# A change to a kernel

A Trainium2 kernel in raw Bass. Each change is traced through the code before it is run; then its result is given, and at the end why.

## The inputs

From the reference program:

~~~python
kernel_name = 'mk_vit_tower_postln_d4_tok_img768_r4_2fa9ba'
~~~

The reference program's inputs, by name, type and shape:

~~~text
x: float32 [64, 3, 96, 96]
L0_tok_W_proj: float32 [192, 768]
L0_tok_b_proj: float32 [192]
L0_attn_W_up: float32 [192, 576]
L0_attn_conv_w: float32 [288, 1, 4]
L0_attn_conv_b: float32 [288]
L0_attn_Wq: float32 [288, 288]
L0_attn_Wk: float32 [288, 288]
L0_attn_Wv: float32 [288, 288]
L0_attn_Wi: float32 [864, 8]
L0_attn_bi: float32 [8]
L0_attn_Wf: float32 [864, 8]
L0_attn_bf: float32 [8]
L0_attn_norm_w: float32 [288]
L0_attn_skip: float32 []
L0_attn_W_down: float32 [288, 192]
L0_ffn_w_in: float32 [1024, 192]
L0_ffn_g_in: float32 [192]
L0_ffn_w_out: float32 [192, 512]
L0_ffn_g_out: float32 [512]
L1_attn_w_qkv: float32 [576, 192]
L1_attn_b_qkv: float32 [576]
L1_attn_w_proj: float32 [192, 192]
L1_attn_b_proj: float32 [192]
L1_attn_projection: float32 [64, 16]
L1_ffn_ln1_g: float32 [192]
L1_ffn_ln1_b: float32 [192]
L1_ffn_qkv_w: float32 [192, 576]
L1_ffn_qkv_b: float32 [576]
L1_ffn_proj_w: float32 [192, 192]
L1_ffn_proj_b: float32 [192]
L1_ffn_ln2_g: float32 [192]
L1_ffn_ln2_b: float32 [192]
L1_ffn_gate_w: float32 [192, 8]
L1_ffn_w1: float32 [8, 192, 768]
L1_ffn_b1: float32 [8, 768]
L1_ffn_w2: float32 [8, 768, 192]
L1_ffn_b2: float32 [8, 192]
L2_attn_W_mem: float32 [192, 204]
L2_attn_conv_k: float32 [4, 1, 204]
L2_attn_W_q: float32 [192, 768]
L2_attn_theta_d_raw: float32 [1, 1, 12, 16, 4]
L2_attn_decay_slopes: float32 [12]
L2_attn_score_scale: float32 [12]
L2_attn_tanh_scale: float32 [12]
L2_attn_W_re: float32 [12, 16, 96]
L2_attn_W_im: float32 [12, 16, 96]
L2_attn_norm_scale: float32 [1, 1, 12, 16]
L2_attn_gate_W: float32 [192, 12]
L2_attn_gate_b: float32 [12]
L2_attn_skip_down_W: float32 [192, 48]
L2_attn_skip_up_W: float32 [48, 1152]
L2_attn_highway_scale: float32 [1, 1, 12, 1]
L2_attn_out_W: float32 [576, 192]
L2_ffn_gate_w: float32 [16, 192]
L2_ffn_shared_wg: float32 [2, 192, 768]
L2_ffn_shared_wu: float32 [2, 192, 768]
L2_ffn_shared_wd: float32 [2, 768, 192]
L2_ffn_wg: float32 [16, 192, 768]
L2_ffn_wu: float32 [16, 192, 768]
L2_ffn_wd: float32 [16, 768, 192]
L3_attn_w_in: float32 [576, 192]
L3_attn_w_out: float32 [192, 192]
L3_ffn_router_w: float32 [192, 8]
L3_ffn_wi: float32 [8, 192, 768]
L3_ffn_wo: float32 [8, 768, 192]
~~~

## The kernel

This version passes the check below. Parts that the changes do not touch are left out, as marked.

~~~python
from contextlib import ExitStack
import concourse.bass as bass
from concourse import mybir
F32 = mybir.dt.float32
BF16 = mybir.dt.bfloat16
ALU = mybir.AluOpType
ACT = mybir.ActivationFunctionType
AX = mybir.AxisListType.X
AXY = mybir.AxisListType.XY
D = 192
CH = 96
IMG = 36
T = 3 * IMG
NT = 22
G = 2
NP = NT // G
C = G * T
BIG = 1e30
LN_EPS = 1e-5
# ... lines 20 to 22 left out
WAY = 4
ROUND = 12582912.0
class Lane:
    def __init__(self, eng, chain, it):
        self.eng, self.chain, self.n, self.it = eng, chain, 0, it
        self.now = eng.snap(it + 1)
    def need(self, *sems):
        for s in sems:
            self.eng.wait_ge(s, self.now)
    def then(self, ins, sem=None):
        if sem is None:
            self.n += 1
            ins.then_inc(self.chain, 1)
            self.eng.wait_ge(self.chain, self.n)
        else:
            ins.then_inc(sem, 1)
            self.eng.wait_ge(sem, self.now)
    def end(self):
        if self.n:
            self.eng.sem_clear(self.chain)
            self.n = 0
class Stage:
    def __init__(self, nc, name, cst):
        self.nc, self.name, self.ctx = nc, name, ExitStack()
        self.psum, self.bank, self.cst = cst.get("psum"), 0, cst
        self.own, self.before = [], cst.get("semaphores", [])
# ... lines 49 to 54 left out
    def sb(self, name, shape, dt=F32):
        return self.ctx.enter_context(self.nc.sbuf_tensor(f"{self.name}_{name}", shape, dt))
    def ps(self, shape):
        size = 1
        for n in shape[1:]:
            size *= n
        banks = self.psum[:, self.bank:self.bank + size // 512, :].rearrange("p a n -> p (a n)")
        self.bank += size // 512
        assert self.bank <= 8
        if len(shape) == 3:
            return banks.rearrange("p (a b) -> p a b", b=shape[2])
        return banks.rearrange("p (a b c) -> p a b c", b=shape[2], c=shape[3])
# ... lines 67 to 73 left out
    def sems(self, *names):
        return [self.sem(n) for n in names]
    def load_ahead(self, sp):
        for dst, src in self.cst["coming"]:
# ... lines 78 to 80 left out
    def arrived(self, sp, sem):
        sp.wait_ge(self.cst["came"], self.cst["came_count"])
        sp.sem_inc(sem, 1)
class Ahead:
    def __init__(self, nc, A, cst, plans):
        self.nc, self.ctx, self.cst = nc, ExitStack(), cst
        self.A, self.plans = A, plans
# ... lines 88 to 98 left out
    def sb(self, name, shape, dt=F32):
        return self.ctx.enter_context(self.nc.sbuf_tensor(f"ahead_{self.key}_{name}", shape, dt))
def bcast(ap, n):
    return bass.AP(tensor=ap.tensor, offset=ap.offset, ap=[[0, n]] + list(ap.ap))
def credit(eng, *sems):
    for s in sems:
        eng.sem_inc(s, 1)
def fetch(pool, h, hx, it, done, fetched):
    pool.wait_ge(done, it + 1)
    pool.tensor_copy(hx[:], h[:, bass.ds(it * G, G), :]).then_inc(fetched, 1)
# ... lines 109 to 113 left out
def turn_tile(pe, out, hx, u, ident):
    for c in range(2):
        last = pe.transpose(out[0:CH, u, c * T:(c + 1) * T], hx[:, u, c * CH:(c + 1) * CH], ident[0:T, 0:T])
    return last
# ... lines 118 to 121 left out
def polish(dve, then, r, v, tmp):
    then(dve.tensor_tensor(tmp, r, r, ALU.mult))
    then(dve.tensor_tensor(tmp, tmp, v, ALU.mult))
    then(dve.tensor_scalar(tmp, tmp, -0.5, 1.5, ALU.mult, ALU.add))
    then(dve.tensor_tensor(r, r, tmp, ALU.mult))
class Norm:
    def __init__(self, S, h, hx):
        self.h, self.hx, self.count = h, hx, NP + 1
# ... lines 130 to 135 stand in the diff
        L.then(dve.tensor_tensor(self.h[:, bass.ds(L.it * G, G), :], (x or self.hx)[:], y, ALU.add))
        L.end()
        for u in range(G):
            t = bass.ds(L.it * G + u, 1)
            ins = dve.bn_stats(self.st[:, t, :].rearrange("p a n -> p (a n)"), self.h[:, t, :].rearrange("p a n -> p (a n)"))
        ins.then_inc(self.done, 1)
    def finish_vector(self, dve, eps=LN_EPS):
        dve.wait_ge(self.done, self.count)
        for t in range(NT):
            ins = dve.bn_aggr(self.mv[:, t, :], self.st[:, t, :])
# ... lines 146 to 160 stand in the diff
        self.now, self.last = eng.snap(it * G + u + 1), None
    def settle(self):
        if self.last:
            self.eng.wait_ge(*self.last)
            self.last = None
def step(lanes, make, sem=None, need=()):
    for L in lanes:
        L.need(*need)
        L.settle()
        ins = make(L.u)
# ... lines 171 to 177 left out
class TileNorm(Norm):
# ... lines 179 to 181 left out
    def add(self, L, y, x=None):
        dve, u = L.eng, L.u
        t = bass.ds(L.it * G + u, 1)
        ht = self.h[:, t, :].rearrange("p a n -> p (a n)")
        L.then(dve.tensor_tensor(ht, ht if x is None else x[:, u, :], y, ALU.add))
        L.end()
        dve.bn_stats(self.st[:, t, :].rearrange("p a n -> p (a n)"), ht).then_inc(self.done, 1)
def fetch_tile(pool, h, hx, it, u, done, fetched):
    pool.wait_ge(done, it * G + u + 1)
    pool.tensor_copy(hx[:, u, :], h[:, bass.ds(it * G + u, 1), :].rearrange("p a n -> p (a n)")).then_inc(fetched, 1)
def fetch_tiles(pool, h, hx, read, fetched):
    for u in range(G):
        pool.tensor_copy(hx[:, u, :], h[:, u, :]).then_inc(fetched, 1)
    with pool.Fori(1, NP) as it:
        for u in range(G):
            for r in read:
                pool.wait_ge(r, it * G + (u + 1 - G))
            pool.tensor_copy(hx[:, u, :], h[:, bass.ds(it * G + u, 1), :].rearrange("p a n -> p (a n)")).then_inc(fetched, 1)
def load(sp, sem, pairs):
    for dst, src in pairs:
        sp.dma_start(dst, src).then_inc(sem, 16)
    sp.wait_ge(sem, 16 * len(pairs))
def stage_tok(nc, A, h, cst):
    K = 768 // 128
    with Stage(nc, "tok", cst) as S:
# ... lines 207 to 209 left out
        py = S.ps([128, 4, 512])
        s_w, s_x0, s_x1, s_y, s_h = S.sems("w", "x0", "x1", "y", "h")
        half = NT // 2
# ... lines 213 to 240 left out
def weights_mlstm(S, A):
    NH, DH, INNER, MC = 8, 36, 288, 3
# ... lines 243 to 246 left out
    wv = S.sb("wv", [CH, MC, INNER])
# ... lines 248 to 262 left out
    bufs = (wup, wq, wk, wv, wqT, wkT, wvT, wgq, wgk, wgv, wd, cw, cb, nw, skip, bif, first0, firstneg, negsel)
# ... lines 264 to 280 left out
def stage_mlstm(nc, A, h, cst):
    NH, DH, INNER, MC = 8, 36, 288, 3
    QS = DH ** -0.5
    ident, cmask = cst["ident"], cst["cmask"]
    with Stage(nc, "ml", cst) as S:
        (wup, wq, wk, wv, wqT, wkT, wvT, wgq, wgk, wgv, wd, cw, cb, nw, skip, bif, first0, firstneg, negsel) = cst["ahead"]["ml"]
        wg = S.sb("wg", [CH, 2, MC, 64])
        maskb = S.sb("maskb", [T, 4, T], BF16)
        identb = S.sb("identb", [T, T], BF16)
        hx = S.sb("hx", [T, G, D])
        hT = S.sb("hT", [CH, G, 2, T])
# ... lines 292 to 295 left out
        vs = S.sb("vs", [T, G, NH, DH + 1])
# ... lines 297 to 305 left out
        sm = S.sb("sm", [T, G, 4, NH])
        y = S.sb("y", [CH, G, MC, T])
        norm = TileNorm(S, h, hx)
        P0, P1, P2, P3 = [S.ps([128, G, 512]) for i in range(4)]
# ... lines 310 to 312 left out
        s_act, s_dve = S.sems("act0", "act1"), S.sems("dve0", "dve1")
        def cut(P, u, n, width, rows=CH):
            return P[0:rows, u, 0:n * width].rearrange("p (m n) -> p m n", n=width)
# ... lines 316 to 322 left out
                def scores(it, a, u):
                    if a:
                        pe.wait_ge(c_c, it * 4 + u + 1)
                    pe.matmul(P0[0:T, u, 0:4 * T], identb[:], maskb[:].rearrange("p h n -> p (h n)"), start=True, stop=True)
                    for i in range(4):
                        pe.matmul(cut(P0, u, 4, T, T)[:, i, :], negsel[:, 2 * i + a, :], gf[:, u, 3, :],
                                  start=False, stop=True, skip_group_check=True)
                    p = 64 * a
                    for i in range(4):
                        ins = pe.matmul(cut(P2, u, 4, T, T)[:, i, :], kT[p:p + 64, u, i, :], qT[p:p + 64, u, i, :],
                                        start=True, stop=True)
                    ins.then_inc(p_ld, 1)
# ... lines 335 to 544 left out
def stage_bitffn(nc, A, h, cst):
    FF = 512
    BF = mybir.dt.bfloat16
# ... lines 548 to 558 left out
        hx = S.sb("hx", [T, G, D])
        xn = S.sb("xn", [T, G, D])
# ... lines 561 to 569 left out
        P0, P1, P2, P3 = [S.ps([128, 2, 512]) for i in range(4)]
# ... lines 571 to 573 left out
        s_dve = S.sems("dve0", "dve1")
# ... lines 575 to 653 left out
                def then(ins):
                    nonlocal n
                    n += 1
                    ins.then_inc(w_dve, 1)
                    dve.wait_ge(w_dve, n)
                then(dve.tensor_copy(idb[:], cst["ident"][0:T, 0:T]))
# ... lines 660 to 703 left out
def weights_performer(S, A):
    NH, DH, M, QG = 12, 16, 64, 4
    wqk = S.sb("wqk", [CH, 2, 768])
    bqk = S.sb("bqk", [128, 6])
    wv = S.sb("wv", [CH, 2, D])
    bv = S.sb("bv", [T, D])
    wo = S.sb("wo", [CH, 2, D])
    bo = S.sb("bo", [T, D])
    proj = S.sb("proj", [128, 128])
    bufs = (wqk, bqk, wv, bv, wo, bo, proj)
# ... lines 714 to 718 left out
def stage_performer(nc, A, h, cst):
    NH, DH, M, QG = 12, 16, 64, 4
    ident, same = cst["ident"], cst["same"]
    with Stage(nc, "pf", cst) as S:
        (wqk, bqk, wv, bv, wo, bo, proj) = cst["ahead"]["pf"]
        hx = S.sb("hx", [T, G, D])
        hb = S.sb("hb", [T, G, D])
        hT = S.sb("hT", [CH, G, 2, T])
        qk = S.sb("qk", [128, G, 6, T])
        fq = S.sb("fq", [128, G, 6, T])
        fk = S.sb("fk", [128, G, 6, T])
        vs = S.sb("vs", [T, G, NH, DH + 1])
        aa = S.sb("aa", [T, G, 2, 3, T])
        rs = S.sb("rs", [T, G, NH])
        on = S.sb("on", [T, G, D])
        oT = S.sb("oT", [CH, G, 2, T])
        norm = TileNorm(S, h, hx)
        P0, P1, P2, P3 = [S.ps([128, G, 512]) for i in range(4)]
# ... lines 737 to 739 left out
        s_act, s_dve = S.sems("act0", "act1"), S.sems("dve0", "dve1")
        NG = 4
        def cut(P, u, n, rows=T):
            return P[0:rows, u, 0:n * T].rearrange("p (m n) -> p m n", n=T)
        def heads(g):
            return [2 * (3 * (g // 2) + i) + g % 2 for i in range(3)]
        def at(it, g, u):
            return it * (NG * G) + (g * G + u + 1)
        with nc.Block() as block:
# ... lines 749 to 815 left out
            def _(act):
                act.wait_ge(s_w, 1)
                with act.Fori(0, NP) as it:
# ... lines 819 to 822 left out
                    for u, L in enumerate(lanes):
                        L.need(p_qkv)
                        for m in range(3):
                            ins = act.activation(qk[:, u, 3 + m, :], cut(P1, u, 3, 128)[:, m, :], ACT.Identity,
                                                 bias=bqk[:, 3 + m:4 + m], scale=1.0)
# ... lines 828 to 841 left out
            def _(dve):
# ... lines 843 to 845 left out
                with dve.Fori(0, NP) as it:
# ... lines 847 to 870 left out
                    for u, L in enumerate(lanes):
                        dve.wait_ge(p_o, at(it, NG - 1, u))
# ... lines 873 to 880 left out
class Moments:
    def __init__(self, S, name, src, mv):
        self.src, self.mv = src, mv
        self.st = S.sb(name + "_st", [T, NT, 6])
        self.vt = S.sb(name + "_vt", [T, 2, NT])
        self.seen, self.var, self.root, self.ready = S.sems(*(f"{name}_{n}" for n in ("seen", "var", "root", "ready")))
    def look(self, dve, t):
        ins = dve.bn_stats(self.st[:, t, :], self.src[:, t, :])
        if t == NT - 1:
            ins.then_inc(self.seen, 1)
    def vector(self, dve, eps=LN_EPS, looked=False):
# ... lines 892 to 899 left out
        dve.tensor_scalar(self.vt[:, 0], self.mv[:, :, 1], eps, None, ALU.add).then_inc(self.var, 1)
        dve.wait_ge(self.root, 1)
        K = Chain(dve, self.ready)
        K.then(dve.reciprocal(self.mv[:, :, 1], self.mv[:, :, 1]))
        polish(dve, K.then, self.mv[:, :, 1], self.vt[:, 0], self.vt[:, 1])
    def scalar(self, act):
        act.wait_ge(self.var, 1)
        act.activation(self.mv[:, :, 1], self.vt[:, 0], ACT.Sqrt).then_inc(self.root, 1)
def normed_tile(L, out, x, mv, g, b, ready):
    dve, u = L.eng, L.u
    t = bass.ds(L.it * G + u, 1)
    L.then(dve.tensor_scalar(out[:, u, :], x[:, u, :], mv[:, t, 0:1].rearrange("p a b -> p (a b)"),
                             mv[:, t, 1:2].rearrange("p a b -> p (a b)"), ALU.subtract, ALU.mult))
# ... lines 913 to 1110 stand in the diff
        ident, side, mv, picks, gates, xT = [cst[k] for k in ("ident", "side", "mv", "picks", "gates", "xT")]
        gelu = kind == "gelu"
        with Stage(nc, "rt_" + kind, cst) as S:
            wg = S.sb("wg", [128, 2, E])
            iota = S.sb("iota", [T, 16])
            hx = S.sb("hx", [T, G, D])
            hT = S.sb("hT", [128, G, 2, T])
# ... lines 1118 to 1122 left out
            gb = S.sb("gb", [T, NT, E])
            if gelu:
                xn = S.sb("xn", [T, G, D])
                lg = S.sb("lg", [T, D])
                lb = S.sb("lb", [T, D])
                b2 = S.sb("b2", [8, D])
                gT = S.sb("gT", [8, 2, 4 * T])
            else:
                xn = hx
            P0, P1, P2, P3 = [S.ps([128, 2, 512]) for i in range(4)]
            (s_w, s_hx, s_done, c_xn, p_T, c_T, c_xT, p_l, v, c_d, c_e, c_g, p_g, c_gT, p_b, c_b) = S.sems(
                *"w hx done c_xn p_T c_T c_xT p_l v c_d c_e c_g p_g c_gT p_b c_b".split())
            s_dve = S.sems("dve0", "dve1")
# ... lines 1136 to 1274 left out
def make_dispatch(kind):
    E, TOP = {"gelu": (8, 2), "swiglu": (16, 2), "relu": (8, 1)}[kind]
# ... lines 1277 to 1279 left out
        rows = cst["side"] if kind == "gelu" else h
        with Stage(nc, "dp_" + kind, cst) as S:
            iota = S.sb("iota", [T, 16])
            before = S.sb("before", [T, T])
# ... lines 1284 to 1288 left out
            end = S.sb("end", [T, E + 1])
# ... lines 1290 to 1355 left out
            got = S.sb("got", [T, WAY, 2, D])
            s_got = cst["got"]
            got_before = cst.setdefault("got_before", [0] * WAY)
            s_add, s_shared = S.sems("add", "shared")
# ... lines 1360 to 1379 left out
                        dve.tensor_tensor(h[:], h[:], cst["side"][:], ALU.add).then_inc(s_shared, 1)
# ... lines 1381 to 1391 left out
                        dve.tensor_scalar(h[:, t, :], h[:, t, :], cst["mv"][:, t, 0:1], cst["mv"][:, t, 1:2], ALU.subtract, ALU.mult)
    return stage_combine
DEEP = 3
def down_width(kind):
    return 6 * D + (6 if kind == "gelu" else 0)
def make_resident(kind):
    E = {"gelu": 8, "swiglu": 16, "relu": 8}[kind]
# ... lines 1399 to 1402 left out
def make_blocks(kind):
# ... lines 1404 to 1408 left out
    E = {"gelu": 8, "swiglu": 16, "relu": 8}[kind]
# ... lines 1410 to 1416 left out
        ident, owner = cst["ident"], cst["owner"]
# ... lines 1418 to 1473 left out
                    def turn(n):
                        pe.wait_ge(s_x[n % DEEP], arrivals(n))
                        if n >= 2:
                            pe.wait_ge(c_T, n - 1)
                        x = xr[:, n % DEEP]
                        pe.transpose(tp[:, n % 2, 0:BLOCK], x[:, 0:128], ident[:])
                        pe.transpose(tp[:, n % 2, BLOCK:2 * BLOCK], x[:, 64:192], ident[:]).then_inc(p_T, 1)
# ... lines 1481 to 1547 left out
                    def turned(n):
                        dve.wait_ge(p_T, n + 1)
                        if n >= 2:
                            dve.wait_ge(s_up, HALF * (n - 1))
                        dve.tensor_copy(xt[:, n % 2].rearrange("p k n -> p (k n)"), tp[:, n % 2, 0:2 * BLOCK]).then_inc(c_T, 1)
# ... lines 1553 to 1579 left out
    xT, side = cst["xT"], cst["side"]
# ... lines 1581 to 1587 left out
        s_w = S.sems("w0", "w1")
# ... lines 1589 to 1670 left out
class Chain:
    def __init__(self, eng, sem, n=0):
        self.eng, self.sem, self.n = eng, sem, n
    def then(self, ins):
        self.n += 1
        ins.then_inc(self.sem, 1)
        self.eng.wait_ge(self.sem, self.n)
def weights_spectral(S, A):
    NH, DH, M, NM, KQ = 12, 16, 4, 204, 6
    F = D * M
# ... lines 1681 to 1690 left out
    wo = S.sb("wo", [CH, 6, D])
# ... lines 1692 to 1699 left out
    bufs = (wm, ck, wq, wg, wsd, wsu, hws, wbd, wo, tri, ta, slope, dist, ssc, tsc, nsc, gbi)
# ... lines 1701 to 1713 left out
    NH, DH, M, NM, KQ = 12, 16, 4, 204, 6
    F = D * M
    DSW, HV, LAT = 96, 48, 48
    TH_MIN, TH_MAX = 0.001, 3.0
    ident = cst["ident"]
    with Stage(nc, "sp", cst) as S:
        (wm, ck, wq, wg, wsd, wsu, hws, wbd, wo, tri, ta, slope, dist, ssc, tsc, nsc, gbi) = cst["ahead"]["sp"]
# ... lines 1721 to 1725 left out
        hx = S.sb("hx", [T, G, D])
# ... lines 1727 to 1740 left out
        oT = S.sb("oT", [128, G, 3, T])
# ... lines 1742 to 1745 left out
        P = [S.ps([128, 4, 512]) for u in range(G)]
# ... lines 1747 to 1749 left out
        s_a, s_dve = S.sems("act0", "act1"), S.sems("dve0", "dve1")
        def cut(u, bank, n, rows):
            return P[u][0:rows, bank, 0:n * T].rearrange("p (m n) -> p m n", n=T)
# ... lines 1753 to 1967 left out
def stage_quantised(nc, A, h, cst):
    NH, DH, TT = 12, 16, NT * T
    BF = mybir.dt.bfloat16
    RMAX = bass.bass_isa.ReduceOp.max
    ident, side = cst["ident"], cst["side"]
    with Stage(nc, "qa", cst) as S:
        wi = S.sb("wi", [CH, 2, 960])
        wo = S.sb("wo", [CH, 2, D])
# ... lines 1976 to 1979 left out
        qk = S.sb("qk", [128, 6, TT])
        E = S.sb("E", [T, NT, 432])
        vb = S.sb("vb", [T, NT, D], BF)
        hx = S.sb("hx", [T, G, D])
        hT = S.sb("hT", [CH, G, 2, T])
# ... lines 1985 to 1988 left out
        mx = S.sb("mx", [T, G, NH])
        p3 = S.sb("spread", [T, G, NH, 3, IMG], BF)
        pT = S.sb("pT", [T, G, 2, 4, T], BF)
# ... lines 1992 to 2006 left out
        end = Moments(S, "end", h, cst["mv"])
        READY_W, READY_P, READY_X = range(1, 4)
        s_dve = S.sems("dve0", "dve1")
        s_tm = S.sem("tm")
        tm = S.sb("tm", [128, 3, NT])
        def cut(P, u, n, rows=T):
            return P[0:rows, u, 0:n * T].rearrange("p (m n) -> p m n", n=T)
# ... lines 2014 to 2017 left out
        with nc.Block() as block:
# ... lines 2019 to 2154 left out
            def _(dve):
# ... lines 2156 to 2204 left out
                with dve.Fori(0, NP) as it:
                    lanes = [TileLane(dve, s_dve[u], it, u) for u in range(G)]
                    src = [qk[:, :, columns(it, u)] for u in range(G)]
# ... lines 2208 to 2304 left out
                dve.sem_inc(s_max, 1)
# ... lines 2306 to 2310 left out
                    dve.tensor_scalar(h[:, t, :], h[:, t, :], cst["mv"][:, t, 0:1], cst["mv"][:, t, 1:2], ALU.subtract, ALU.mult)
# ... lines 2312 to 2320 left out
def run_part(nc, A, h, cst, part):
    ahead, stages = part
# ... lines 2323 to 2328 left out
def tower(nc, A, out, h_in=None):
    cst = {}
    with Stage(nc, "tower", cst) as S:
        cst["semaphores"] = []
        h = S.sb("h", [T, NT, D])
        cst |= {"ident": S.sb("ident", [128, 128]), "cmask": S.sb("cmask", [T, 4, T]), "same": S.sb("same", [T, 4, T]),
               "smask": S.sb("smask", [T, 4, T])}
        loaded = ["ident", "cmask", "same", "smask"]
        cst["psum"] = S.ctx.enter_context(nc.psum_tensor("psum", [128, 8, 512], F32))
        cst["side"] = S.sb("side", [T, NT, D])
        cst["xs"] = nc.dram_tensor("rows_in", (MAXB * BLOCK, D), F32, kind="Internal").ap()
        cst["ys"] = nc.dram_tensor("rows_out", (MAXB * BLOCK, D), F32, kind="Internal").ap()
        cst["slots"] = S.sb("slots", [T, 2, NT], mybir.dt.uint32)
        cst["owner"] = S.sb("owner", [1, MAXB], mybir.dt.int32)
        cst["picks"] = S.sb("picks", [T, NT, 2])
# ... lines 2344 to 2349 stand in the diff
        cst["came"], cst["came_count"] = S.sem("came"), 0
        cst["got"] = S.sems(*(f"got{i}" for i in range(WAY)))
        cst["semaphores"] = []
        with nc.Block() as block:
# ... lines 2354 to 2357 left out
            def _(sp):
                sp.wait_ge(s_z, 1)
                sp.dma_start(cst["xs"].rearrange("(a p) n -> p a n", p=128),
                             zeros[:].unsqueeze(1).broadcast_to([128, MAXB * BLOCK // 128, D])).then_inc(s_clean, 16)
# ... lines 2362 to 2377 left out
def spread(w, axis, width, to):
    import numpy as np
    w = np.moveaxis(np.asarray(w), axis, -1)
    g = w.reshape(w.shape[:-1] + (-1, width))
    out = np.zeros(g.shape[:-1] + (to,), np.float32)
    out[..., :width] = g
    return np.moveaxis(out.reshape(w.shape[:-1] + (-1,)), -1, axis)
def layout(I):
    import numpy as np
    A = {}
# ... lines 2388 to 2393 left out
    same = n[:, None] // IMG == n[None, :] // IMG
# ... lines 2395 to 2421 left out
    w, b = np.asarray(I["L1_attn_w_qkv"]).T, np.asarray(I["L1_attn_b_qkv"])
    A["pf_wqk"] = spread(w[:, 0:384], 1, 16, 32)
    A["pf_bqk"] = spread(b[0:384], 0, 16, 32).reshape(6, 128).T
    A["pf_wv"], A["pf_bv"] = w[:, 384:], b[384:]
    A["pf_wo"], A["pf_bo"] = I["L1_attn_w_proj"].T, I["L1_attn_b_proj"]
    pr = np.zeros((128, 128), np.float32)
    for i in range(4):
        pr[32 * i:32 * i + 16, i % 2 * 64:i % 2 * 64 + 64] = I["L1_attn_projection"].T
# ... lines 2430 to 2440 stand in the diff
        w = np.asarray(w)
        return w.reshape(len(w), 6, 128, D).transpose(0, 2, 1, 3).reshape(len(w), 128, -1)
    def packed(*parts):
        parts = [np.asarray(p) for p in parts]
        if len(parts) == 2:
            sides = [p.reshape(len(p), D, 6, 128) for p in parts]
# ... lines 2447 to 2491 left out
    A = {k: nc.dram_tensor("in_" + k, v.shape, F32, kind="ExternalInput").ap() for k, v in arrays.items()}
# ... lines 2493 to 2497 left out
~~~

## The check

Each version is built for the chip and then run in the instruction-level simulator with its race detector on. The run must end, and the outputs must be finite and agree with the reference within bounds. A version can fail by a data race, a semaphore race, a deadlock, NaN or inf, wrong values, a read of memory that it has not written, or a refusal by the build. The simulator fills memory that was never written with NaN and refuses most reads of bytes that still belong to an earlier tile.

## Change 1, to the kernel above

~~~diff
--- before.py
+++ after.py
@@ -130,6 +130,7 @@
         self.st = S.sb("nst", [T, NT, 6])
         self.mv = S.sb("nmv", [T, NT, 2])
         self.vt = S.sb("nvt", [T, 2, NT])
+        self.var_out, self.r = S.cst["hvar"], S.cst["hr"]
         self.done, self.var, self.root, self.inv = S.sems("n_done", "n_var", "n_root", "n_inv")
     def add(self, L, y, x=None):
         dve = L.eng
@@ -146,15 +147,16 @@
         ins.then_inc(self.inv, 1)
         dve.wait_ge(self.inv, 1)
         dve.tensor_scalar(self.vt[:, 0], self.mv[:, :, 1], eps, None, ALU.add).then_inc(self.var, 1)
+        dve.tensor_copy(self.var_out[:], self.mv[:, :, 1])
         dve.wait_ge(self.root, 1)
         K = Chain(dve, self.inv, 1)
-        K.then(dve.reciprocal(self.mv[:, :, 1], self.mv[:, :, 1]))
-        polish(dve, K.then, self.mv[:, :, 1], self.vt[:, 0], self.vt[:, 1])
+        K.then(dve.reciprocal(self.r[:], self.r[:]))
+        polish(dve, K.then, self.r[:], self.vt[:, 0], self.vt[:, 1])
         for t in range(NT):
-            ins = dve.tensor_scalar(self.h[:, t, :], self.h[:, t, :], self.mv[:, t, 0:1], self.mv[:, t, 1:2], ALU.subtract, ALU.mult)
+            ins = dve.tensor_scalar(self.h[:, t, :], self.h[:, t, :], self.mv[:, t, 0:1], self.r[:, t:t + 1], ALU.subtract, ALU.mult)
     def finish_scalar(self, act):
         act.wait_ge(self.var, 1)
-        act.activation(self.mv[:, :, 1], self.vt[:, 0], ACT.Sqrt).then_inc(self.root, 1)
+        act.activation(self.r[:], self.vt[:, 0], ACT.Sqrt).then_inc(self.root, 1)
 class TileLane(Lane):
     def __init__(self, eng, chain, it, u):
         self.eng, self.chain, self.n, self.it, self.u = eng, chain, 0, it, u
@@ -913,198 +915,308 @@
     L.then(dve.tensor_tensor(out[:, u], out[:, u], g[:], ALU.mult))
     L.then(dve.tensor_tensor(out[:, u], out[:, u], b[:], ALU.add), ready)
 def weights_attention(S, A):
-    NH, DH = 12, 16
-    NG = 4
-    wqk = S.sb("wqk", [CH, 2, 768])
-    bqk = S.sb("bqk", [128, 6])
-    wv = S.sb("wv", [CH, 2, D])
-    bv = S.sb("bv", [T, D])
-    wo = S.sb("wo", [CH, 2, D])
-    bo = S.sb("bo", [T, D])
-    lg = S.sb("lg", [T, D])
-    lb = S.sb("lb", [T, D])
-    bufs = (wqk, bqk, wv, bv, wo, bo, lg, lb)
+    wqk = S.sb("wqk", [CH + 1, 2, 2 * D])
+    wv = S.sb("wv", [CH + 1, 2, D])
+    wo = S.sb("wo", [CH + 1, 2, D])
+    lg = S.sb("lg", [CH, 2])
+    lb = S.sb("lb", [CH, 2])
+    kmask = S.sb("kmask", [CH, 2])
+    bufs = (wqk, wv, wo, lg, lb, kmask)
     return bufs, [
-        (wqk[:], A["at_wqk"].rearrange("(k p) n -> p k n", p=CH)), (bqk[:], A["at_bqk"]),
-        (wv[:], A["at_wv"].rearrange("(k p) n -> p k n", p=CH)), (bv[:], bcast(A["at_bv"], T)),
-        (wo[:], A["at_wo"].rearrange("(k p) n -> p k n", p=CH)), (bo[:], bcast(A["at_bo"], T)),
-        (lg[:], bcast(A["at_g"], T)), (lb[:], bcast(A["at_b"], T))]
+        (wqk[0:CH], A["at_wqk"].rearrange("(k p) n -> p k n", p=CH)), (wqk[CH:CH + 1, 1], A["at_bqk"]),
+        (wv[0:CH], A["at_wv"].rearrange("(k p) n -> p k n", p=CH)), (wv[CH:CH + 1, 1], A["at_bv"]),
+        (wo[0:CH], A["at_wo"].rearrange("(k p) n -> p k n", p=CH)), (wo[CH:CH + 1, 1], A["at_bo"]),
+        (lg[:], A["at_g"]), (lb[:], A["at_b"]), (kmask[:], A["kmask"])]
 def stage_attention(nc, A, h, cst):
-    NH, DH = 12, 16
+    NH, DH, GR = 12, 16, 3
     ident, smask, side = cst["ident"], cst["smask"], cst["side"]
-    NG = 4
     with Stage(nc, "at", cst) as S:
-        (wqk, bqk, wv, bv, wo, bo, lg, lb) = cst["ahead"]["at"]
-        mv = S.sb("mv", [T, NT, 2])
-        hx = S.sb("hx", [T, G, D])
-        hb = S.sb("hb", [T, G, D])
-        xn = S.sb("xn", [T, G, D])
-        hT = S.sb("hT", [CH, G, 2, T])
-        qk = S.sb("qk", [128, G, 6, T])
-        vs = S.sb("vs", [T, G, NH, DH])
-        sm = S.sb("sm", [T, G, 2, 3, T])
-        mx = S.sb("mx", [T, G, NG, 2, 3])
-        pp = S.sb("pp", [T, G, 2, 3, T])
-        pT = S.sb("pT", [T, G, 3, T])
-        rs = S.sb("rs", [T, G, NH])
-        on = S.sb("on", [T, G, D])
-        oT = S.sb("oT", [CH, G, 2, T])
-        before = Moments(S, "before", h, mv)
+        (wqk, wv, wo, lg, lb, kmask) = cst["ahead"]["at"]
+        r2 = S.sb("r2", [T, 3, NT])
+        xn = S.sb("xn", [T, 2, G, D])
+        hT = S.sb("hT", [CH + 1, 2, 2, C])
+        q = S.sb("q", [CH, 2, 2, C])
+        kz = S.sb("kz", [CH, 2, 2, 2, C])
+        vz = S.sb("vz", [T, 2, G, 6, 2, 32])
+        half = S.sb("half", [T, 2, 32])
+        maskb = S.sb("maskb", [T, 4 * T], BF16)
+        identb = S.sb("identb", [T, T], BF16)
+        mx = S.sb("mx", [T, 2, NH])
+        pp = S.sb("pp", [T, 2, GR, 4, T])
+        pT = S.sb("pT", [T, 2, 4, GR, T])
+        rd = S.sb("rd", [CH, 2, 2 * T])
+        oT = S.sb("oT", [CH + 1, 2, 2, C])
         after = Moments(S, "after", side, cst["mv"])
-        P0, P1, P2, P3 = [S.ps([128, G, 512]) for i in range(4)]
-        (s_w, s_hx, s_done, c_xn, p_hT, c_hT, p_qkv, c_q, c_k, c_v, p_s, c_s, c_e, p_t, c_t, p_o,
-         c_on, p_oT, c_oT, p_y) = S.sems(
-            *"w hx done c_xn p_hT c_hT p_qkv c_q c_k c_v p_s c_s c_e p_t c_t p_o c_on p_oT c_oT p_y".split())
-        s_dve = S.sems("dve0", "dve1")
-        def cut(P, u, n, rows=T):
-            return P[0:rows, u, 0:n * T].rearrange("p (m n) -> p m n", n=T)
-        def at(it, g, u):
-            return it * (NG * G) + (g * G + u + 1)
-        def score_bank(g):
-            return [P0, P3][g % 2]
+        bank = lambda b: S.psum[:, b, :]
+        SC, TR, PO, BX, BY = (0, 1, 2), (3, 4), 5, 6, 7
+        (s_w, s_fix, s_ready, s_line, s_var, s_root, s_r2, s_xn, p_A, c_A, p_q, c_q, p_k, c_k, p_v, c_v, p_s, c_mx, c_sub, c_e,
+         p_t, c_t, p_o, c_rd, c_o, p_y, c_y) = S.sems(
+            *"w fix ready line var root r2 xn p_A c_A p_q c_q p_k c_k p_v c_v p_s c_mx c_sub c_e p_t c_t p_o c_rd c_o p_y c_y".split())
+        def cols(u):
+            return slice(u * T, u * T + T)
         with nc.Block() as block:
             @block.sync
             def _(sp):
+                S.arrived(sp, s_w)
                 S.clear_before(sp)
-                S.arrived(sp, s_w)
             @block.gpsimd
             def _(pool):
-                credit(pool, s_done)
-                credit(pool, s_done)
-                with pool.Fori(0, NP) as it:
-                    for u in range(G):
-                        fetch_tile(pool, h, hx, it, u, s_done, s_hx)
+                F = Chain(pool, s_fix)
+                F.then(pool.memset(vz[:], 0.0))
+                F.then(pool.memset(half[:], 0.0))
+                F.then(pool.memset(hT[CH:CH + 1], 1.0))
+                F.then(pool.memset(oT[CH:CH + 1], 1.0))
+                pool.wait_ge(s_r2, 1)
+                for t in range(NT):
+                    p, u = t // G, t % G
+                    if p >= 2:
+                        pool.wait_ge(p_A, p - 1)
+                    pool.tensor_scalar(xn[:, p % 2, u, :], h[:, t, :], r2[:, 0, t:t + 1], None, ALU.mult).then_inc(s_xn, 1)
             @block.tensor
             def _(pe):
-                def scores(it, g, u):
-                    if g >= 2:
-                        pe.wait_ge(c_s, at(it, g - 2, u))
-                    for i in range(3):
-                        ins = pe.matmul(cut(score_bank(g), u, 3)[:, i, :], qk[32 * g:32 * g + 32, u, i, :],
-                                        qk[32 * g:32 * g + 32, u, 3 + i, :], start=True, stop=True)
+                def turn(p):
+                    pe.wait_ge(s_xn, 2 * p + 2)
+                    if p >= 1:
+                        pe.wait_ge(c_k, p)
+                    if p >= 3:
+                        pe.wait_ge(c_y, p - 2)
+                    for k in range(2):
+                        for u in range(G):
+                            o = k * C + u * T
+                            ins = pe.transpose(bank(BX)[0:CH, o:o + T], xn[:, p % 2, u, k * CH:(k + 1) * CH], ident[0:T, 0:T])
+                    ins.then_inc(p_A, 1)
+                def project(p, b, w, m, m0):
+                    for k in range(2):
+                        n = CH + k
+                        ins = pe.matmul(bank(b)[0:CH, m * C:m * C + C], w[0:n, k, (m0 + m) * CH:(m0 + m + 1) * CH],
+                                        hT[0:n, p % 2, k, :], start=(k == 0), stop=(k == 1))
+                    return ins
+                def queries(p, m):
+                    if m == 0:
+                        pe.wait_ge(c_A, p + 1)
+                        if p:
+                            pe.wait_ge(c_v, 2 * p)
+                    ins = project(p, BY, wqk, m, 0)
+                    if m:
+                        ins.then_inc(p_q, 1)
+                def keys(p):
+                    pe.wait_ge(c_A, p + 1)
+                    for m in range(2):
+                        ins = project(p, BX, wqk, m, 2)
+                    ins.then_inc(p_k, 1)
+                def values(p):
+                    pe.wait_ge(c_q, p + 1)
+                    for u in range(G):
+                        for k in range(2):
+                            n = CH + k
+                            ins = pe.matmul(bank(BY)[0:T, u * D:u * D + D], hT[0:n, p % 2, k, cols(u)], wv[0:n, k, :],
+                                            start=(k == 0), stop=(k == 1))
+                    ins.then_inc(p_v, 1)
+                def scores(t):
+                    p, u = t // G, t % G
+                    pe.wait_ge(c_q, p + 1)
+                    pe.wait_ge(c_k, p + 1)
+                    for j in range(GR):
+                        if t:
+                            pe.wait_ge(c_sub, GR * (t - 1) + j + 1)
+                        pe.matmul(bank(SC[j])[0:T, 0:4 * T], identb[:], maskb[:], start=True, stop=False, skip_group_check=True)
+                    for m in range(2):
+                        for e in range(2):
+                            for j in range(GR):
+                                r = slice(32 * j, 32 * j + 32)
+                                o = (2 * m + e) * T
+                                ins = pe.matmul(bank(SC[j])[0:T, o:o + T], q[r, p % 2, m, cols(u)], kz[r, p % 2, m, e, cols(u)],
+                                                start=False, stop=True, skip_group_check=True)
                     ins.then_inc(p_s, 1)
-                def turn(it, g, u):
-                    pe.wait_ge(c_e, at(it, g, u))
-                    if g:
-                        pe.wait_ge(c_t, at(it, g - 1, u))
-                    for i in range(3):
-                        ins = pe.transpose(cut(P1, u, 3)[:, i, :], pp[:, u, g % 2, i, :], ident[0:T, 0:T])
-                    ins.then_inc(p_t, 1)
-                def values(it, g, u):
-                    pe.wait_ge(c_t, at(it, g, u))
-                    for i in range(3):
-                        hd = 4 * i + g
-                        ins = pe.matmul(P2[0:T, u, hd * DH:(hd + 1) * DH], pT[:, u, i, :], vs[:, u, hd, :], start=True, stop=True)
+                def transposes(t, which):
+                    pe.wait_ge(c_e, GR * t + GR)
+                    for i in which:
+                        if 4 * t + i >= 2:
+                            pe.wait_ge(c_t, 4 * t + i - 1)
+                        for j in range(GR):
+                            ins = pe.transpose(bank(TR[i % 2])[0:T, j * T:j * T + T], pp[:, t % 2, j, i, :], ident[0:T, 0:T])
+                        ins.then_inc(p_t, 1)
+                def attend(t):
+                    p, u = t // G, t % G
+                    pe.wait_ge(c_v, t + 1)
+                    if t:
+                        pe.wait_ge(c_o, t)
+                    for i in range(4):
+                        pe.wait_ge(c_t, 4 * t + i + 1)
+                        m, e = i // 2, i % 2
+                        for total in range(2):
+                            o = 2 * T * total + m * T
+                            for j in range(GR):
+                                w = half[:, e, :] if total else vz[:, p % 2, u, 3 * m + j, e, :]
+                                ins = pe.matmul(bank(PO)[32 * j:32 * j + 32, o:o + T], w, pT[:, t % 2, i, j, :],
+                                                start=(i == 0 and total == 0), stop=(e == 1), skip_group_check=True)
                     ins.then_inc(p_o, 1)
+                def output(p):
+                    pe.wait_ge(c_o, 2 * p + 2)
+                    pe.wait_ge(c_k, min(p + 3, NP))
+                    if p:
+                        pe.wait_ge(c_y, p)
+                    for u in range(G):
+                        for m in range(2):
+                            n = CH + m
+                            ins = pe.matmul(bank(BX)[0:T, u * D:u * D + D], oT[0:n, p % 2, m, cols(u)], wo[0:n, m, :],
+                                            start=(m == 0), stop=(m == 1))
+                    ins.then_inc(p_y, 1)
                 pe.wait_ge(s_w, 1)
-                with pe.Fori(0, NP) as it:
-                    lanes = [TileLane(pe, None, it, u) for u in range(G)]
-                    for u, L in enumerate(lanes):
-                        L.need(c_xn)
-                        turn_tile(pe, P3, xn, u, ident).then_inc(p_hT, 1)
-                    for u, L in enumerate(lanes):
-                        L.need(c_hT)
-                        for m in range(6):
-                            for k in range(2):
-                                pe.matmul(cut([P0, P1][m // 3], u, 3, 128)[:, m % 3, :], wqk[:, k, m * 128:(m + 1) * 128],
-                                          hT[:, u, k, :], start=(k == 0), stop=(k == 1))
-                        for k in range(2):
-                            ins = pe.matmul(P2[0:T, u, 0:D], hT[:, u, k, :], wv[:, k, :], start=(k == 0), stop=(k == 1))
-                        ins.then_inc(p_qkv, 1)
-                    for g in range(NG + 2):
-                        for u, L in enumerate(lanes):
-                            if g == 0:
-                                L.need(c_q, c_k, c_v)
-                            if g < NG:
-                                scores(it, g, u)
-                        for u in range(G):
-                            if g >= 2:
-                                values(it, g - 2, u)
-                            if 1 <= g <= NG:
-                                turn(it, g - 1, u)
-                    for u, L in enumerate(lanes):
-                        L.need(c_on)
-                        turn_tile(pe, P3, on, u, ident).then_inc(p_oT, 1)
-                    for u, L in enumerate(lanes):
-                        L.need(c_oT)
-                        for k in range(2):
-                            ins = pe.matmul(P0[0:T, u, 0:D], oT[:, u, k, :], wo[:, k, :], start=(k == 0), stop=(k == 1))
-                        ins.then_inc(p_y, 1)
+                pe.wait_ge(s_fix, 4)
+                pe.wait_ge(s_ready, 2)
+                turn(0)
+                queries(0, 0)
+                queries(0, 1)
+                keys(0)
+                values(0)
+                for p in range(NP):
+                    more = p + 1 < NP
+                    scores(2 * p)
+                    if more:
+                        turn(p + 1)
+                    if p:
+                        transposes(2 * p - 1, (0, 1))
+                    if more:
+                        queries(p + 1, 0)
+                    if p:
+                        transposes(2 * p - 1, (2, 3))
+                    if more:
+                        queries(p + 1, 1)
+                    if p:
+                        attend(2 * p - 1)
+                    scores(2 * p + 1)
+                    transposes(2 * p, (0, 1))
+                    if more:
+                        keys(p + 1)
+                    transposes(2 * p, (2, 3))
+                    if more:
+                        values(p + 1)
+                    attend(2 * p)
+                    if p:
+                        output(p - 1)
+                transposes(NT - 1, (0, 1))
+                transposes(NT - 1, (2, 3))
+                attend(NT - 1)
+                output(NP - 1)
             @block.scalar
             def _(act):
+                def turned(p):
+                    act.wait_ge(p_A, p + 1)
+                    for k in range(2):
+                        ins = act.activation(hT[0:CH, p % 2, k, :], bank(BX)[0:CH, k * C:k * C + C], ACT.Identity,
+                                             bias=lb[:, k:k + 1], scale=lg[:, k:k + 1])
+                    ins.then_inc(c_A, 1)
+                def queries(p):
+                    act.wait_ge(p_q, p + 1)
+                    act.activation(q[:, p % 2], bank(BY)[0:CH, 0:2 * C].rearrange("p (m n) -> p m n", m=2), ACT.Copy,
+                                   scale=DH ** -0.5).then_inc(c_q, 1)
+                def values(p):
+                    act.wait_ge(p_v, p + 1)
+                    for u in range(G):
+                        flat = vz[:, p % 2, u].rearrange("p a b n -> p (a b n)").rearrange("p (a n) -> p a n", n=64)
+                        for e in range(2):
+                            src = bank(BY)[0:T, u * D:u * D + D].rearrange("p (a e n) -> p a e n", e=2, n=DH)[:, :, e, :]
+                            ins = act.copy(flat[:, :, 48 * e:48 * e + DH], src)
+                        ins.then_inc(c_v, 1)
+                def turned_p(t, which):
+                    for i in which:
+                        act.wait_ge(p_t, 4 * t + i + 1)
+                        if t >= 2:
+                            act.wait_ge(p_o, t - 1)
+                        act.copy(pT[:, t % 2, i], bank(TR[i % 2])[0:T, 0:GR * T].rearrange("p (j n) -> p j n", j=GR)).then_inc(c_t, 1)
+                def exps(t):
+                    for j in range(GR):
+                        act.wait_ge(c_sub, GR * t + j + 1)
+                        act.activation(pp[:, t % 2, j], pp[:, t % 2, j], ACT.Exp).then_inc(c_e, 1)
                 act.wait_ge(s_w, 1)
-                before.scalar(act)
-                with act.Fori(0, NP) as it:
-                    lanes = [TileLane(act, None, it, u) for u in range(G)]
-                    for u, L in enumerate(lanes):
-                        L.need(p_hT)
-                        act.copy(hT[:, u], cut(P3, u, 2, CH)).then_inc(c_hT, 1)
-                    for u, L in enumerate(lanes):
-                        L.need(p_qkv)
-                        for m in range(3):
-                            ins = act.activation(qk[:, u, 3 + m, :], cut(P1, u, 3, 128)[:, m, :], ACT.Identity,
-                                                 bias=bqk[:, 3 + m:4 + m], scale=1.0)
-                        ins.then_inc(c_k, 1)
-                    for g in range(NG + 1):
-                        for u in range(G):
-                            if g < NG:
-                                act.wait_ge(c_s, at(it, g, u))
-                                if g >= 2:
-                                    act.wait_ge(p_t, at(it, g - 2, u))
-                                for i in range(3):
-                                    hd = 4 * i + g
-                                    ins = act.activation(pp[:, u, g % 2, i, :], sm[:, u, g % 2, i, :], ACT.Exp,
-                                                         bias=mx[:, u, g, 1, i:i + 1], accum_out=rs[:, u, hd:hd + 1])
-                                ins.then_inc(c_e, 1)
-                        for u in range(G):
-                            if g:
-                                act.wait_ge(p_t, at(it, g - 1, u))
-                                if g >= 2:
-                                    act.wait_ge(p_o, at(it, g - 2, u))
-                                act.copy(pT[:, u], cut(P1, u, 3)).then_inc(c_t, 1)
-                    for u, L in enumerate(lanes):
-                        L.need(p_oT)
-                        act.copy(oT[:, u], cut(P3, u, 2, CH)).then_inc(c_oT, 1)
+                act.wait_ge(s_fix, 4)
+                act.wait_ge(s_var, 1)
+                act.activation(r2[:, 1, :], r2[:, 0, :], ACT.Sqrt).then_inc(s_root, 1)
+                turned(0)
+                queries(0)
+                values(0)
+                for p in range(NP):
+                    more = p + 1 < NP
+                    if more:
+                        turned(p + 1)
+                    if p:
+                        turned_p(2 * p - 1, range(4))
+                    exps(2 * p)
+                    if more:
+                        queries(p + 1)
+                    turned_p(2 * p, range(4))
+                    exps(2 * p + 1)
+                    if more:
+                        values(p + 1)
+                turned_p(NT - 1, range(4))
                 after.scalar(act)
             @block.vector
             def _(dve):
+                def keys(p):
+                    dve.wait_ge(p_k, p + 1)
+                    src = bank(BX)[0:CH, 0:2 * C].rearrange("p (m n) -> p m n", m=2)
+                    for e in range(2):
+                        ins = dve.tensor_scalar(kz[:, p % 2, :, e, :], src, kmask[:, e:e + 1], None, ALU.mult)
+                    ins.then_inc(c_k, 1)
+                def peaks(t):
+                    dve.wait_ge(p_s, t + 1)
+                    got = [bank(SC[j])[0:T, 0:4 * T].rearrange("p (i n) -> p i n", i=4) for j in range(GR)]
+                    for j in range(GR):
+                        dve.tensor_reduce(mx[:, t % 2, 4 * j:4 * j + 4], got[j], AX, ALU.max).then_inc(c_mx, 1)
+                    if t >= 2:
+                        dve.wait_ge(p_t, 4 * (t - 1))
+                    for j in range(GR):
+                        dve.wait_ge(c_mx, GR * t + j + 1)
+                        dve.tensor_tensor(pp[:, t % 2, j], got[j], mx[:, t % 2, 4 * j:4 * j + 4].unsqueeze(2).broadcast_to([T, 4, T]),
+                                          ALU.subtract).then_inc(c_sub, 1)
+                def shares(t):
+                    p, u = t // G, t % G
+                    dve.wait_ge(p_o, t + 1)
+                    if p >= 2:
+                        dve.wait_ge(p_y, p - 1)
+                    dve.reciprocal(rd[:, t % 2, :], bank(PO)[0:CH, 2 * T:4 * T]).then_inc(c_rd, 1)
+                    dve.wait_ge(c_rd, t + 1)
+                    dve.tensor_tensor(oT[0:CH, p % 2, :, cols(u)], bank(PO)[0:CH, 0:2 * T].rearrange("p (m n) -> p m n", m=2),
+                                      rd[:, t % 2, :].rearrange("p (m n) -> p m n", m=2), ALU.mult).then_inc(c_o, 1)
+                def add(p):
+                    dve.wait_ge(p_y, p + 1)
+                    dve.tensor_tensor(side[:, 2 * p:2 * p + 2, :], h[:, 2 * p:2 * p + 2, :],
+                                      bank(BX)[0:T, 0:2 * D].rearrange("p (u n) -> p u n", u=G), ALU.add).then_inc(c_y, 1)
+                    dve.wait_ge(c_y, p + 1)
+                    for u in range(G):
+                        after.look(dve, 2 * p + u)
+                V = Chain(dve, s_line)
+                V.then(dve.tensor_tensor(r2[:, 2, :], cst["hr"][:], cst["hr"][:], ALU.mult))
+                V.then(dve.tensor_tensor(r2[:, 2, :], r2[:, 2, :], cst["hvar"][:], ALU.mult))
+                V.then(dve.tensor_scalar(r2[:, 0, :], r2[:, 2, :], LN_EPS, None, ALU.add))
+                dve.sem_inc(s_var, 1)
+                dve.tensor_copy(maskb[:], smask[:].rearrange("p a n -> p (a n)"))
+                dve.tensor_copy(identb[:], ident[0:T, 0:T]).then_inc(s_ready, 1)
+                dve.wait_ge(s_fix, 2)
+                for e in range(2):
+                    ins = dve.memset(half[:, e, 16 * e:16 * e + 16], 1.0)
+                ins.then_inc(s_ready, 1)
+                dve.wait_ge(s_root, 1)
+                V.then(dve.tensor_copy(r2[:, 2, :], r2[:, 0, :]))
+                V.then(dve.reciprocal(r2[:, 0, :], r2[:, 1, :]))
+                polish(dve, V.then, r2[:, 0, :], r2[:, 2, :], r2[:, 1, :])
+                dve.sem_inc(s_r2, 1)
                 dve.wait_ge(s_w, 1)
-                before.vector(dve)
-                with dve.Fori(0, NP) as it:
-                    lanes = [TileLane(dve, s_dve[u], it, u) for u in range(G)]
-                    for u, L in enumerate(lanes):
-                        L.need(s_hx)
-                        normed_tile(L, xn, hx, mv, lg, lb, c_xn)
-                        dve.tensor_tensor(hb[:, u], hx[:, u], bo[:], ALU.add)
-                    for u, L in enumerate(lanes):
-                        L.need(p_qkv)
-                        for m in range(3):
-                            ins = dve.tensor_scalar(qk[:, u, m, :], cut(P0, u, 3, 128)[:, m, :], bqk[:, m:m + 1], None, ALU.add)
-                        ins.then_inc(c_q, 1)
-                        dve.tensor_tensor(vs[:, u], P2[0:T, u, 0:D].rearrange("p (h n) -> p h n", h=NH),
-                                          bv[:].rearrange("p (h n) -> p h n", h=NH), ALU.add).then_inc(c_v, 1)
-                    for g in range(NG):
-                        for u, L in enumerate(lanes):
-                            dve.wait_ge(p_s, at(it, g, u))
-                            if g >= 2:
-                                dve.wait_ge(c_e, at(it, g - 2, u))
-                            L.then(dve.scalar_tensor_tensor(sm[:, u, g % 2], cut(score_bank(g), u, 3), DH ** -0.5, smask[:, 0:3, :],
-                                                            ALU.mult, ALU.add))
-                            L.then(dve.tensor_reduce(mx[:, u, g, 0, :], sm[:, u, g % 2], AX, ALU.max))
-                            dve.tensor_scalar(mx[:, u, g, 1, :], mx[:, u, g, 0, :], -1.0, None, ALU.mult).then_inc(c_s, 1)
-                    for u, L in enumerate(lanes):
-                        dve.wait_ge(p_o, at(it, NG - 1, u))
-                        L.then(dve.reciprocal(rs[:, u], rs[:, u]))
-                        L.end()
-                        L.then(dve.tensor_tensor(on[:, u, :].rearrange("p (h n) -> p h n", h=NH),
-                                                 P2[0:T, u, 0:D].rearrange("p (h n) -> p h n", h=NH),
-                                                 rs[:, u, :].unsqueeze(2).broadcast_to([T, NH, DH]), ALU.mult), c_on)
-                    for u, L in enumerate(lanes):
-                        L.need(p_y)
-                        dve.tensor_tensor(side[:, bass.ds(it * G + u, 1), :].rearrange("p a n -> p (a n)"), hb[:, u],
-                                          P0[0:T, u, 0:D], ALU.add).then_inc(s_done, 1)
-                dve.wait_ge(s_done, NT + 2)
-                after.vector(dve)
+                keys(0)
+                for p in range(NP):
+                    peaks(2 * p)
+                    if p:
+                        shares(2 * p - 1)
+                    peaks(2 * p + 1)
+                    if p + 1 < NP:
+                        keys(p + 1)
+                    shares(2 * p)
+                    if p:
+                        add(p - 1)
+                shares(NT - 1)
+                add(NP - 1)
+                after.vector(dve, looked=True)
 def make_route(kind):
     E, TOP = {"gelu": (8, 2), "swiglu": (16, 2), "relu": (8, 1)}[kind]
     def stage_route(nc, A, h, cst):
@@ -2344,6 +2456,7 @@
         cst["xT"] = S.sb("xT", [128, 2, NT * T])
         cst["gates"] = S.sb("gates", [T, NT, 2])
         cst["mv"] = S.sb("mv", [T, NT, 2])
+        cst["hvar"], cst["hr"] = S.sb("hvar", [T, NT]), S.sb("hr", [T, NT])
         s_c, s_z, s_clean, s_out = S.sems("const", "zeros", "clean", "out")
         zeros = S.sb("zeros", [128, D])
         cst["sent"], cst["sent_count"] = S.sem("sent"), 0
@@ -2430,11 +2543,11 @@
     A["pf_proj"] = pr
     A["iota"] = np.tile(np.arange(16), (T, G, 1))
     w, b = np.asarray(I["L1_ffn_qkv_w"]), np.asarray(I["L1_ffn_qkv_b"])
-    A["at_wqk"] = spread(w[:, 0:384], 1, 16, 32)
-    A["at_bqk"] = spread(b[0:384], 0, 16, 32).reshape(6, 128).T
-    A["at_wv"], A["at_bv"] = w[:, 384:], b[384:]
-    A["at_wo"], A["at_bo"] = I["L1_ffn_proj_w"], I["L1_ffn_proj_b"]
-    A["at_g"], A["at_b"] = I["L1_ffn_ln1_g"], I["L1_ffn_ln1_b"]
+    A["at_wqk"], A["at_bqk"] = w[:, 0:384], b[None, 0:384]
+    A["at_wv"], A["at_bv"] = w[:, 384:], b[None, 384:]
+    A["at_wo"], A["at_bo"] = I["L1_ffn_proj_w"], np.asarray(I["L1_ffn_proj_b"])[None]
+    A["at_g"], A["at_b"] = [np.asarray(I["L1_ffn_ln1_" + n]).reshape(2, CH).T for n in "gb"]
+    A["kmask"] = np.arange(CH)[:, None] // 16 % 2 == np.arange(2)
     A["gelu_g"], A["gelu_b"], A["gelu_b2"] = I["L1_ffn_ln2_g"], I["L1_ffn_ln2_b"], I["L1_ffn_b2"]
     A["gelu_gate"] = I["L1_ffn_gate_w"]
     def down(w):
~~~

### Trace

1. Inventory, in diff order.
 - `Norm.__init__`, `finish_vector`, `finish_scalar`: the variance is copied to `cst["hvar"]`; the root and reciprocal move from `mv[:, :, 1]` to `cst["hr"]`.
 - `weights_attention`: 97-row `wqk`, `wv`, `wo` with bias rows, `lg`/`lb` as [96,2], a new `kmask`.
 - `stage_attention`: rewritten without Fori; SC = banks 0-2, TR = 3-4, PO = 5, BX = 6, BY = 7; 27 semaphores plus those of `after`; `arrived` now precedes `clear_before`.
 - `tower`: `hvar`, `hr` are [T, NT].
 - - `layout`: new shapes for the `at_*` arrays other than `at_wv` and `at_wo`, and a new `kmask`.

2. Norm. Does the copy see the variance? `dve.wait_ge(self.inv, 1)` covers the aggregation, and nobody now overwrites `mv[:, :, 1]`. ACT writes `r` from `vt[:, 0]` and increments `root`. DVE waits, takes the reciprocal and polishes, each step chained. The final `tensor_scalar` reads `self.r[:, t:t + 1]` after the last chain wait. The next stage reads both buffers in a later Block. Both are allocated in `tower` before the parts run.

3. Replacement for `before`. After the norm, h has mean 0 and variance r²·var. `V` forms hr², times hvar, plus LN_EPS into `r2[:, 0]`. ACT roots it into row 1. DVE, after `s_root`, saves row 0 in row 2, writes 1/row 1 into row 0 and polishes with row 1 as scratch. ACT's read of row 0 is finished by `s_root`. `sem_inc(s_var)` and `sem_inc(s_r2)` are sequencer instructions, but each follows a chain wait, so completion is established. That performer precedes attention is in omitted lines; the L1_attn and L1_ffn array names agree with it.

4. Initialisation. The pool chain gives `s_fix` 1 to 4: vz, half, hT row 96, oT row 96. DVE waits for 2 before writing ones in `half`. PE waits for 4 and `s_ready` 2; ACT waits for 4 before touching hT or vz. `wqk[96, 0]` is never loaded: is it read? `n = CH + k` gives 96 rows for k = 0 and 97 for k = 1, so only the loaded row in chunk 1 is read. The same holds for wv and wo.

5. Layout and algebra. q block m, rows 32j..32j+31 hold heads 6m+2j+e. `kmask` is 1 where (c//16)%2 == e, so kz isolates one head. V: in the 64-wide view, offset 48e puts e=0 in block 0 columns 0-15 and e=1 in block 1 columns 16-31; source head is 2(3m+j)+e. These match. `half[:, e]` sums the same rows. Scale 0.25 applies to q with its bias; before, it applied to the scores. `at_g` reshape(2,96).T matches channel k·96+p. Residual is h plus the output with its bias row: the old hb + y. `kmask` is boolean, and `same` and `iota` are also non-float arrays in the same dictionary; the conversion is not printed.

6. PSUM written-bits. Scores: the mask matmul starts bank SC[j] over columns 0:432, later ones accumulate. PO: at i=0, total=0 each j starts on its own quadrant 32j. The Trainium skill on PSUM says the clear covers the bank times the written quadrants, so j=1 leaves quadrant 0's bits. Sum columns 216:324 then find clear bits and overwrite; i=1 accumulates; i=2 opens columns 108:216 and 324:432 and i=3 adds. Projections close each two-matmul group before the next starts, so a later clear harms nothing. All 96 rows by 432 columns are written before `reciprocal`. Row tiles j use separate banks for the row-tiled score matmuls, with the full-height mask issued earlier.

7. Bank BX. Order: turn(0), keys(0), then per trip p: turn(p+1), keys(p+1), output(p-1). Is turn(q) after the previous output is read? That is output(q-3), and `c_y >= q-2` equals add(q-3). keys waits `c_A >= p+1`. output(p') waits `c_k >= p'+3`, the read of keys(p'+2); at p'=9 and 10 the min gives 11. For q=2 no output has been issued yet. Closed, and ACT and DVE never read BX together because a PE write lies between.

8. Bank BY. queries(q,0) waits `c_v >= 2q`, values(q-1)'s two increments. values(q) waits `c_q >= q+1`. Only ACT reads it. TR: index n=4t+i waits `c_t >= n-1`, copy n-2. SC[j] waits `c_sub >= 3(t-1)+j+1`, which follows both DVE reads. PO waits `c_o >= t`.

9. SBUF reuse. pp: peaks(t) waits `p_t >= 4(t-1)`, transposes(t-2) complete. pT: `p_o >= t-1`, attend(t-2). xn: `p_A >= p-1`. oT: `p_y >= p-1`, output(p-2). vz carries no direct wait: does values(p+1) on ACT overwrite what attend(2p-1) reads? Slot (p+1)%2 belongs to p-1. ACT waits `p_v >= p+2`, and PE issues values(p+1) after attend(2p-1). The Trainium skill on TensorE states that matmuls complete in program order, so the wait closes it. hT, q and kz close likewise: values(p-1) precedes turn(p+1), scores(2p-1) precedes queries(p+1) and keys(p+1).

10. Deadlock, first trips. PE turn(0) needs s_xn=2, from pool after s_r2, from DVE after root; ACT needs only s_w, s_fix, s_var. Trip 0: scores(0), turn(1), queries(1,·) with c_A=2 from turned(1) and c_v=2 from values(0); scores(1) needs c_sub=3 from peaks(0); transposes(0) need c_e=3. ACT then copies four, with PE needing c_t 1 and 2 for i=2,3. attend(0) leads to shares(0). Trip 1: transposes(1) need c_e=6, supplied by exps(1) before values(1); attend(1) needs c_o=1; scores(3) needs peaks(2), whose p_t>=4 is met. output(0) needs c_o=2 and c_k=3, both given before DVE blocks on p_y.

11. Last trip, p=10. `more` is false. attend(19), scores(21), transposes(20), attend(20), output(9) with c_o=20, c_k=11, c_y=9 from add(8). DVE then does shares(20), add(9). PE transposes(21), attend(21) with c_o=21; shares(21) gives 22; output(10) needs c_y=10, add(9). add(10) looks at tile 21 and raises `seen`. No cycle.

12. Operands. Start partitions are 0, 32, 64 or 96. No DVE instruction has two PSUM tensors; pool touches only SBUF. Same-engine RAW: mx waits c_mx, rd waits c_rd, side waits c_y before bn_stats. kmask is read after DVE's s_w wait, lg/lb after ACT's. New stage buffers total about 50 KiB, far below the qa stage's qk and E alone (95,040 bytes), which fit.

13. Swapped sync lines: `s_w` belongs to this stage while `clear_before` by its name and `self.before` takes the older list; its body is not printed, and nothing printed makes the swap harmful.

14. Weighing. No fault was found. The riskiest new access is ACT's write of vz against attend(2p-1), closed by `act.wait_ge(p_v, p + 1)` through PE's order. The forecast is that the check passes.

Verdict before the run: it passes the check (chance of passing: 85 in 100).

### Result

The version passed the check. It also gave the right result on a Trainium2 chip.

## Why change 1 passed

A near version failed with a data race:

~~~text
RaceCondition: Serialization hazard (Pool instruction with Q7 core 6 writing SBUF partitions 96-111 then Pool instruction with Q7 core 0 writing SBUF partitions 96-111): the earlier instruction is Pool instruction #73 and engine Pool is only synchronized with Pool instructions through #71 when the current instruction issues; two Q7 cores both reading, or both writing, the same 16 SBUF partitions at the same time can corrupt data and hang the Pool engine (seen on trn2 hardware). Make the Pool engine wait for the earlier instruction's completion before it issues the current one.
Earlier instruction:
I-2040 :  PL Memset out=[dt.float32@at_half_set:[[64, 108], [1, 64]]] mode=Const constant=0 
[cut]
~~~

From that version to this one (the hunks that bear on the fault; 6 others are left out):

~~~diff
--- before.py
+++ after.py
@@ -963,8 +962,9 @@
             @block.gpsimd
             def _(pool):
-                pool.memset(vz[:], 0.0)
-                pool.memset(half[:], 0.0)
-                pool.memset(hT[CH:CH + 1], 1.0)
-                pool.memset(oT[CH:CH + 1], 1.0).then_inc(s_fix, 1)
+                F = Chain(pool, s_fix)
+                F.then(pool.memset(vz[:], 0.0))
+                F.then(pool.memset(half[:], 0.0))
+                F.then(pool.memset(hT[CH:CH + 1], 1.0))
+                F.then(pool.memset(oT[CH:CH + 1], 1.0))
                 pool.wait_ge(s_r2, 1)
                 for t in range(NT):
~~~

The easiest place to break is the run of Pool memsets. `half` starts at partition 0 and spans T = 108 partitions, so core 6 writes 96 to 107, inside the message's 96-111. `hT[CH:CH + 1]` starts at 96, so core 0 serves that same group. The rule comes from the message: two cores must not write the same 16 partitions at once, and Pool has to wait for the earlier instruction. The GPSIMD page of the Trainium skill agrees that consecutive Pool instructions are no barrier between cores.

The near version issued four bare memsets, with one increment after the last. Its message names the `at_half` memset as #73, with Pool synchronised only through #71. The later instruction is cut from the message and is likely the `hT` memset. Here `F = Chain(pool, s_fix)` puts a wait behind every memset, so `half` is complete before `hT` starts. The wait for 4 also separates the `oT` memset (start 96) from the first `xn` write (start 0). The pool alone raises `s_fix`, to 4, and DVE's marks are on `s_ready`, which keeps `dve.wait_ge(s_fix, 2)` about the memsets of `vz` and `half` only.

The trace in hindsight. The forecast rests on steps 7 to 11, whose bank, slot and wait counts hold on recount: `turn(q)` needs add(q-3), `output(9)` and `output(10)` need `c_k` 11, and the buffers with `after` come to 51,360 bytes. Step 4 recorded that the chain gives `s_fix` 1 to 4 but never asked which Q7 cores write partitions 96 and up. Step 12 listed start 96 without that test, so step 14's riskiest access, the `vz` write, is not the place the near run exposed. Step 3's stage order, step 5's `kmask` conversion and step 13's `clear_before` rested on left-out lines. The pass settles them for this build and input.

To carry over. When consecutive Pool instructions start at different partitions, count the Q7 cores from each operand's start and require a completion wait wherever two different cores touch the same 16 partitions.
